# A change to a kernel

A Trainium2 kernel in Tile for eight cores. Each change is traced through the code before it is run; then its result is given, and at the end why.

## The inputs

From the reference program:

~~~python
kernel_name = 'mk_seq_postln_d1_jaxref_r4_aea2b0'
~~~

The reference program's inputs, by name, type and shape, before any split over the cores:

~~~text
L0_attn_x: bfloat16 [8, 512, 256]
L0_attn_w_down_q: bfloat16 [128, 256]
L0_attn_w_down_kv: bfloat16 [128, 256]
L0_attn_w_up_q: bfloat16 [1024, 128]
L0_attn_w_up_k: bfloat16 [1024, 128]
L0_attn_w_up_v: bfloat16 [1024, 128]
L0_attn_w_out: bfloat16 [256, 1024]
L0_attn_ln_scale: bfloat16 [256]
L0_attn_ln_bias: bfloat16 [256]
L0_ffn_w1_w: bfloat16 [1024, 256]
L0_ffn_w1_s: bfloat16 [1024]
L0_ffn_w2_w: bfloat16 [1024, 256]
L0_ffn_w2_s: bfloat16 [1024]
L0_ffn_h1_w: bfloat16 [1024, 1024]
L0_ffn_h1_s: bfloat16 [1024]
L0_ffn_h2_w: bfloat16 [1024, 1024]
L0_ffn_h2_s: bfloat16 [1024]
L0_ffn_w3_w: bfloat16 [256, 1024]
L0_ffn_w3_s: bfloat16 [256]
~~~

## The kernel

This version passes the check below.

~~~python
import numpy as np
import ml_dtypes
from contextlib import ExitStack
from concourse import mybir
BF = mybir.dt.bfloat16
FP16 = mybir.dt.float16
F32 = mybir.dt.float32
AF = mybir.ActivationFunctionType
OP = mybir.AluOpType
AX = mybir.AxisListType
CORES = ("core_a", "core_b", "hbm")
def input_shard_spec():
    return {
        "L0_attn_x": (CORES, None, None),
    }
def _tables():
    bf = ml_dtypes.bfloat16
    ident = np.eye(128, dtype=np.float32)
    sel = np.zeros((128, 128), np.float32)
    sel[0, :] = 1.0
    sel[64, :] = 1.0
    inv = 1.0 / 10000.0 ** (np.arange(0, 64, 2, dtype=np.float32) / 64)
    ang = np.outer(np.arange(512, dtype=np.float32), inv)
    full_c = np.concatenate([np.cos(ang), np.cos(ang)], -1)[:, ::2]
    full_s = np.concatenate([np.sin(ang), np.sin(ang)], -1)[:, ::2]
    freq = (np.arange(128) % 64) // 2
    cos = full_c.T[freq]
    sin = full_s.T[freq] * np.where(np.arange(128) % 2 == 0, -1.0, 1.0)[:, None]
    a = np.concatenate([ident, 2.0 * ident, sel], 1).astype(bf)
    b = np.concatenate([cos, sin, ident], 1).astype(np.float16)
    return a, b
def kernel(tc, ins, outs):
    nc = tc.nc
    out = outs[0]
    x = ins["L0_attn_x"]
    EPS = 1e-5
    tabA, tabB = _tables()
    tA = nc.inline_tensor(tabA, name="tabA")
    tB = nc.inline_tensor(tabB, name="tabB")
    ET = mybir.EngineType
    with ExitStack() as es:
        cst = es.enter_context(tc.sbuf_pool(name="cst", bufs=1))
        wk = es.enter_context(tc.sbuf_pool(name="wk", bufs=2))
        psx = es.enter_context(tc.psum_pool(name="psx", bufs=1))
        psum_stack = ExitStack()
        pse = psum_stack.enter_context(tc.psum_pool(name="pse", bufs=3))
        psv = psum_stack.enter_context(tc.psum_pool(name="psv", bufs=1))
        def etile(dt=F32):
            return pse.tile([128, 2, 512 if dt == F32 else 1024], dt, tag="e", name="e")
        def vtile(n=512, dt=F32):
            return psv.tile([128, n], dt, tag="v", name="v")
        def xtile(n=512, dt=F32):
            return psx.tile([128, n], dt, tag="x", name="x")
        consts = cst.tile([128, 384], BF, name="consts")
        ident, ident2, sel = [consts[:, i * 128:(i + 1) * 128] for i in range(3)]
        x_sb = cst.tile([128, 4, 256], BF, name="x_sb")
        tab = cst.tile([128, 1152], FP16, name="tab")
        cosT, sinT, ident16 = tab[:, 0:512], tab[:, 512:1024], tab[:, 1024:1152]
        wd = cst.tile([128, 2, 256], BF, name="wd")
        rowsL = cst.tile([4, 128], BF, name="rowsL")
        rows = cst.tile([32, 128], BF, name="rows")
        wT = {nm: cst.tile([128, 1024], BF, name="wT_" + nm) for nm in "qkv"}
        wTs = cst.tile([128, 2, 256], BF, name="wTs")
        wgO = cst.tile([128, 8, 256], BF, name="wgO")
        wgA = cst.tile([128, 2, 2, 1024], BF, name="wgA")
        wgB = cst.tile([128, 8, 8, 128], BF, name="wgB")
        wgC = cst.tile([128, 8, 8, 128], BF, name="wgC")
        wg3 = cst.tile([128, 8, 256], BF, name="wg3")
        s3 = cst.tile([128, 256], BF, name="s3")
        def row(ap):
            return ap.rearrange("(a b) -> a b", b=128)
        es.enter_context(tc.manual_schedule())
        x_r = x[0].rearrange("(c p) f -> p c f", p=128)
        nc.sync.dma_start(out=x_sb[:, 0:2], in_=x_r[:, 0:2])
        nc.sync.dma_start(out=x_sb[:, 2:4], in_=x_r[:, 2:4])
        nc.scalar.dma_start(out=wd[:, 0, :], in_=ins["L0_attn_w_down_q"][:, :])
        nc.sync.dma_start(out=consts[:], in_=tA[:, :])
        nc.scalar.dma_start(out=wd[:, 1, :], in_=ins["L0_attn_w_down_kv"][:, :])
        nc.sync.dma_start(out=rowsL[0:2, :], in_=row(ins["L0_attn_ln_scale"][:]))
        nc.scalar.dma_start(out=tab[:, 1024:1152], in_=tB[:, 1024:1152])
        nc.sync.dma_start(out=rowsL[2:4, :], in_=row(ins["L0_attn_ln_bias"][:]))
        for nm in "qkv":
            nc.sync.dma_start_transpose(out=wT[nm][:], in_=ins["L0_attn_w_up_" + nm][:, :])
        for i, nm in enumerate(["w1_s", "w2_s", "h1_s", "h2_s"]):
            nc.sync.dma_start(out=rows[8 * i:8 * i + 8, :], in_=row(ins["L0_ffn_" + nm][:]))
        nc.sync.dma_start(out=s3[:], in_=ins["L0_ffn_w3_s"][:].rearrange("(o f) -> o f", o=1).broadcast_to([128, 256]))
        def load_wide(dst, nm):
            for i in range(2):
                yield lambda i=i: nc.sync.dma_start_transpose(
                    out=dst[:, 4 * i:4 * i + 4, :], in_=ins[nm][:, i * 512:(i + 1) * 512])
        def load_rows(dst, nm):
            for i in range(2):
                yield lambda i=i: nc.sync.dma_start_transpose(
                    out=dst[:, :, i * 512:(i + 1) * 512], in_=ins[nm][i * 512:(i + 1) * 512, :])
        def load_blocks(dst, nm):
            for o in range(8):
                yield lambda o=o: nc.sync.dma_start_transpose(
                    out=dst[:, o], in_=ins[nm][o * 128:(o + 1) * 128, :])
        loads = [*load_wide(wgO, "L0_attn_w_out"), *load_rows(wgA[:, 0], "L0_ffn_w1_w"),
                 *load_rows(wgA[:, 1], "L0_ffn_w2_w"), *load_wide(wg3, "L0_ffn_w3_w"),
                 *load_blocks(wgB, "L0_ffn_h1_w"), *load_blocks(wgC, "L0_ffn_h2_w")]
        def load(n):
            for f in loads[:n]:
                f()
            del loads[:n]
        every = [cst.tile([128, 8, n * 256], BF, name=f"every{i}") for i, n in enumerate((2, 1, 1))]
        def gather(dst, src, sem):
            inc = cc.remote_dma_broadcast_einops(dst, src, remote_sem=sem, repeat="R p f -> S p R f")
            cc.wait_inc(sem, inc, acquire=[dst])
        warm = cst.tile([128, 512], BF, name="warm")
        nc.vector.memset(warm[:], 0.0)
        mhalf = cst.tile([128, 4], F32, name="mhalf")
        nc.gpsimd.memset(mhalf[:], -0.5)
        one4 = cst.tile([128, 4], F32, name="one4")
        nc.gpsimd.memset(one4[:], 1.0)
        nc.gpsimd.tensor_tensor(one4[:], one4[:], mhalf[:], op=OP.pow)
        mts = [cst.tile([128, 512], BF, name=f"mt{i}") for i in range(2)]
        for m in mts:
            nc.gpsimd.memset(m[:], 0.0)
        v_sb = cst.tile([128, 4, 16, 65], BF, name="v_sb")
        nc.gpsimd.memset(v_sb[:, :, :, 64:65], 1.0)
        def rstd_of(mv, n, tag):
            t = wk.tile([128, n], F32, tag="ve" + tag, name="ve")
            nc.gpsimd.tensor_scalar(t[:], mv, EPS, None, op0=OP.add)
            r = wk.tile([128, n], F32, tag="rs" + tag, name="rs")
            nc.gpsimd.tensor_tensor(r[:], t[:], mhalf[:, 0:n], op=OP.pow)
            return r
        st = cst.tile([128, 4, 6], F32, name="st")
        mv = cst.tile([128, 4, 2], F32, name="mv")
        rs = []
        for hf in range(2):
            for c in (2 * hf, 2 * hf + 1):
                nc.vector.bn_stats(st[:, c, :], x_sb[:, c, :])
            for c in (2 * hf, 2 * hf + 1):
                nc.vector.bn_aggr(mv[:, c, :], st[:, c, :])
            rs.append(rstd_of(mv[:, 2 * hf:2 * hf + 2, 1], 2, f"a{hf}"))
        wps = etile()
        def warm_pe(n):
            for _ in range(n):
                nc.tensor.matmul(wps[:, 0, :], warm[:, 0:128], warm[:], start=True, stop=True)
        warm_pe(8)
        wdT = cst.tile([128, 2, 2, 128], BF, name="wdT")
        scl = cst.tile([128, 4], F32, name="scl")
        pt = vtile(1024, BF)
        for a in range(2):
            for b in range(2):
                o = (a * 2 + b) * 128
                nc.tensor.transpose(pt[:, o:o + 128], wd[:, a, b * 128:(b + 1) * 128], ident)
        nc.tensor.transpose(pt[:, 512:516], rowsL[:], ident[0:4, 0:4])
        nc.scalar.copy(wdT[:].rearrange("p a b f -> p (a b f)"), pt[:, 0:512])
        nc.scalar.copy(scl[:], pt[:, 512:516])
        nc.scalar.dma_start(out=tab[:, 0:1024], in_=tB[:, 0:1024])
        warm_pe(3)
        xh = cst.tile([128, 4, 256], FP16, name="xh")
        for c in range(4):
            nc.vector.tensor_scalar(xh[:, c, :], x_sb[:, c, :], mv[:, c, 0:1], rs[c // 2][:, c % 2:c % 2 + 1],
                                    op0=OP.subtract, op1=OP.mult)
        def up_swap(i):
            src = wT["qk"[i]][:, 0:256].rearrange("p (j e) -> p j e", e=2)
            dst = wTs[:, i, :].rearrange("p (j e) -> p j e", e=2)
            for e in range(2):
                nc.gpsimd.tensor_copy(dst[:, :, 1 - e], src[:, :, e])
        ph = [xtile(512, FP16), etile(FP16)[:, 0, 0:512]]
        for c in range(4):
            for d in range(2):
                nc.tensor.transpose(ph[d][:, c * 128:(c + 1) * 128], xh[:, c, d * 128:(d + 1) * 128], ident16)
        up_swap(0)
        up_swap(1)
        hT = cst.tile([128, 2, 512], FP16, name="hT")
        nc.scalar.activation(hT[:, 0, :], ph[0], AF.Identity, scale=scl[:, 0:1], bias=scl[:, 2:3])
        nc.vector.tensor_scalar(hT[:, 1, :], ph[1], scl[:, 1:2], scl[:, 3:4], op0=OP.mult, op1=OP.add)
        cT = [cst.tile([128, 512], FP16, name=f"cT{a}") for a in range(2)]
        pc = [xtile(), vtile()]
        for a in range(2):
            for d in range(2):
                nc.tensor.matmul(pc[a][:], wdT[:, a, d, :], hT[:, d, :], start=d == 0, stop=d == 1)
        nc.vector.tensor_scalar(cT[0][:], pc[0][:], 0.125, None, op0=OP.mult)
        nc.scalar.copy(cT[1][:], pc[1][:])
        qkr = [cst.tile([128, 2, 512], FP16, name=f"r{p}") for p in range(8)]
        cb = cosT.unsqueeze(1).broadcast_to([128, 2, 512])
        sb = sinT.unsqueeze(1).broadcast_to([128, 2, 512])
        AB = {}
        def proj(p, i, ps, swapped=False):
            nm = ("q", "k")[i]
            w = wTs[:, i, p * 128:(p + 1) * 128] if swapped else wT[nm][:, p * 128:(p + 1) * 128]
            nc.tensor.matmul(ps, w, cT[i][:], start=True, stop=True)
        def ab_tiles(p):
            AB[p] = [wk.tile([128, 2, 512], FP16, tag=t, name=t) for t in ("A", "B", "t1", "t2")]
        def stage_P(p, i, ps):
            if i == 0:
                ab_tiles(p)
            A, B = AB[p][0:2]
            proj(p, i, ps)
            nc.scalar.copy(A[:, i, :], ps)
            if i == 1:
                for e in range(2):
                    nc.sync.dma_start(out=B[e:128:2], in_=A[1 - e:128:2])
        def rope_t1(p):
            (nc.vector if p in (1, 2, 3, 5) else nc.gpsimd).tensor_tensor(AB[p][2][:], AB[p][0][:], cb, op=OP.mult)
        def rope_r(p):
            A, B, t1, t2 = AB[p]
            nc.gpsimd.tensor_tensor(t2[:], B[:], sb, op=OP.mult)
            nc.gpsimd.tensor_tensor(qkr[p][:], t1[:], t2[:], op=OP.add)
        load(3)
        ab_tiles(0)
        A, B, t1, t2 = AB[0]
        pAq, pBq, pAk, pBk = etile(), etile(), etile(), vtile()
        proj(0, 0, pAq[:, 0, :])
        proj(0, 0, pBq[:, 0, :], True)
        proj(0, 1, pAk[:, 0, :])
        proj(0, 1, pBk[:], True)
        nc.scalar.copy(A[:, 1, :], pAk[:, 0, :])
        nc.scalar.copy(B[:, 1, :], pBk[:])
        nc.vector.tensor_tensor(t1[:, 0, :], pAq[:, 0, :], cosT, op=OP.mult)
        nc.vector.tensor_tensor(t2[:, 0, :], pBq[:, 0, :], sinT, op=OP.mult)
        nc.vector.tensor_tensor(qkr[0][:, 0, :], t1[:, 0, :], t2[:, 0, :], op=OP.add)
        nc.vector.tensor_tensor(t1[:, 1, :], A[:, 1, :], cosT, op=OP.mult)
        nc.vector.tensor_tensor(t2[:, 1, :], B[:, 1, :], sinT, op=OP.mult)
        nc.vector.tensor_tensor(qkr[0][:, 1, :], t1[:, 1, :], t2[:, 1, :], op=OP.add)
        ab_tiles(1)
        pA, pB = etile(), etile()
        for i in range(2):
            proj(1, i, pA[:, i, :])
        for i in range(2):
            proj(1, i, pB[:, i, :], True)
        nc.scalar.copy(AB[1][0][:].rearrange("p a b -> p (a b)"), pA[:].rearrange("p a b -> p (a b)"))
        nc.scalar.copy(AB[1][1][:].rearrange("p a b -> p (a b)"), pB[:].rearrange("p a b -> p (a b)"))
        DIRECT = (0,)
        mxs = {}
        def stage_M(p, c):
            r = qkr[p]
            s = etile()
            for h in range(2):
                nc.tensor.matmul(s[:, h, :], r[h * 64:(h + 1) * 64, 0, c:512:4],
                                 r[h * 64:(h + 1) * 64, 1, :], start=True, stop=True)
            if c == 0:
                mxs[p] = wk.tile([128, 2, 4], BF, tag="mx", name="mx")
            nc.vector.tensor_reduce(mxs[p][:, :, c], s[:], axis=AX.X, op=OP.max, negate=True)
        def stage_MT(p):
            if p in DIRECT:
                return
            for h in range(2):
                nc.sync.dma_start(out=mts[p % 2][64 * h:64 * h + 1, :].rearrange("o (p c) -> o p c", c=4),
                                  in_=mxs[p][:, h, :])
        pTs = {}
        def stage_X(p, c):
            r = qkr[p]
            s = etile()
            for h in range(2):
                nc.tensor.matmul(s[:, h, :], r[h * 64:(h + 1) * 64, 0, c * 128:(c + 1) * 128],
                                 r[h * 64:(h + 1) * 64, 1, :], start=True, stop=True)
            mx = wk.tile([128, 2], F32, tag="mxd", bufs=3, name="mxd")
            nc.vector.tensor_reduce(mx[:], s[:], axis=AX.X, op=OP.max, negate=True)
            if c == 0:
                pTs[p] = wk.tile([128, 2, 4, 512], BF, tag="pT", bufs=3, name="pT")[:]
            def ex():
                pr = wk.tile([128, 2, 512], BF, tag="pr", bufs=4, name="pr")
                for h in range(2):
                    nc.scalar.activation(pr[:, h, :], s[:, h, :], AF.Exp, bias=mx[:, h:h + 1])
                nc.sync.dma_start_transpose(
                    out=pTs[p].rearrange("p h k q -> p (h k) q")[:, :, c * 128:(c + 1) * 128],
                    in_=pr[:].rearrange("p h k -> p (h k)"))
                if c == 3:
                    pTs[p] = pTs[p].rearrange("p h k q -> p k h q")
            return ex
        def stage_E(p, c, defer=False):
            r = qkr[p]
            if c == 0:
                pTs[p] = wk.tile([128, 4, 2, 512], BF, tag="pT", bufs=3, name="pT")[:]
            pT = pTs[p]
            ss = etile()
            for h in range(2):
                nc.tensor.matmul(ss[:, h, :], r[h * 64:(h + 1) * 64, 1, c * 128:(c + 1) * 128],
                                 r[h * 64:(h + 1) * 64, 0, :], start=True, stop=False)
            for h in range(2):
                nc.tensor.matmul(ss[:, h, :], sel[h * 64:(h + 1) * 64, :],
                                 mts[p % 2][h * 64:(h + 1) * 64, :], start=False, stop=True)
            def ex():
                nc.scalar.activation(pT[:, c], ss[:], AF.Exp)
            if defer:
                return ex
            ex()
        at = cst.tile([128, 4, 1024], BF, name="at")
        atT = cst.tile([128, 8, 512], BF, name="atT")
        avs = {}
        def stage_V(p, i):
            h, half = i // 2, i % 2
            hh = 2 * p + h
            if half == 0:
                avs[hh] = vtile()
            av = avs[hh][:, 0:260].rearrange("p (c f) -> p c f", c=4)
            for c in (2 * half, 2 * half + 1):
                for k in range(4):
                    nc.tensor.matmul(av[:, c, :], pTs[p][:, k, h, c * 128:(c + 1) * 128],
                                     v_sb[:, k, hh, :], start=k == 0, stop=k == 3)
        def stage_N(p, h):
            hh = 2 * p + h
            av = avs[hh][:, 0:260].rearrange("p (c f) -> p c f", c=4)
            rc = wk.tile([128, 4, 1], F32, tag="rc", name="rc")
            nc.vector.reciprocal(rc[:], av[:, :, 64:65])
            nc.vector.tensor_tensor(at[:, :, hh * 64:(hh + 1) * 64], av[:, :, 0:64],
                                    rc[:].broadcast_to([128, 4, 64]), op=OP.mult)
        def stage_AT(p):
            pa = xtile(512, BF)
            for c in range(4):
                nc.tensor.transpose(pa[:, c * 128:(c + 1) * 128], at[:, c, p * 128:(p + 1) * 128], ident)
            nc.scalar.copy(atT[:, p, :], pa[:])
        sclF = cst.tile([128, 32], F32, name="sclF")
        def share_rows():
            p = xtile(64, BF)
            nc.tensor.transpose(p[:, 0:32], rows[:], ident[0:32, 0:32])
            nc.scalar.copy(sclF[:], p[:, 0:32])
        def v_proj(c):
            for hf in range(2):
                p = (xtile if hf else vtile)()
                nc.tensor.matmul(p[:], cT[1][:, c * 128:(c + 1) * 128], wT["v"][:, hf * 512:(hf + 1) * 512],
                                 start=True, stop=True)
                nc.scalar.copy(v_sb[:, c, hf * 8:(hf + 1) * 8, 0:64], p[:].rearrange("p (h f) -> p h f", h=8))
        stage_P(2, 0, xtile()[:])
        stage_P(2, 1, vtile()[:])
        rope_t1(1)
        rope_r(1)
        x0 = [stage_X(0, c) for c in range(3)]
        stage_P(3, 0, xtile()[:])
        stage_P(3, 1, vtile()[:])
        x0[0]()
        x0.append(stage_X(0, 3))
        for f in x0[1:]:
            f()
        rope_t1(2)
        rope_r(2)
        v_proj(0)
        stage_M(1, 0)
        stage_M(1, 1)
        stage_M(1, 2)
        v_proj(1)
        stage_M(1, 3)
        stage_MT(1)
        rope_t1(3)
        rope_r(3)
        v_proj(2)
        v_proj(3)
        stage_M(2, 0)
        stage_P(4, 0, vtile()[:])
        stage_P(4, 1, xtile()[:])
        rope_t1(4)
        rope_r(4)
        stage_M(2, 1)
        share_rows()
        def P(p, i):
            return lambda: stage_P(p, i, xtile()[:])
        def rope(p):
            rope_t1(p)
            rope_r(p)
        def AT(p):
            return lambda: stage_AT(p)
        misc = {
            (1, 0): P(5, 0), (1, 1): P(5, 1), (1, 2): P(6, 0), (1, 3): P(6, 1),
            (2, 0): P(7, 0), (2, 1): AT(0), (2, 3): P(7, 1),
            (3, 1): AT(1), (4, 1): AT(2), (5, 1): AT(3), (6, 1): AT(4), (7, 1): AT(5),
        }
        t1s = {(1, 2): 5, (2, 2): 6, (3, 2): 7}
        yo, rs2 = {}, {}
        def out_proj(c, js):
            if 0 in js:
                yo[c] = xtile(256)[:] if c == 0 else ftile(tag="f")[:]
                nc.tensor.matmul(yo[c], ident2, x_sb[:, c, :], start=True, stop=False)
            for j in js:
                nc.tensor.matmul(yo[c], atT[:, j, c * 128:(c + 1) * 128], wgO[:, j, :],
                                 start=False, stop=j == 7)
        seq = [(p, c) for p in range(8) for c in range(4)]
        for p in range(1, 8):
            for i in range(4):
                s = 4 * p + i
                ex = None
                if s + 6 < len(seq):
                    ex = (stage_X if seq[s + 6][0] in DIRECT else stage_M)(*seq[s + 6])
                if p not in DIRECT:
                    stage_E(p, i)
                if ex:
                    ex()
                if i == 1 and p < 7:
                    stage_MT(p + 1)
                if i != 1:
                    load(1)
                if (p, i) in t1s:
                    rope(t1s[(p, i)])
                stage_V(p - 1, i)
                if i % 2 == 1:
                    stage_N(p - 1, i // 2)
                f = misc.get((p, i))
                if f:
                    f()
        nc.gpsimd.tensor_tensor(wg3[:], wg3[:], s3[:].unsqueeze(1).broadcast_to([128, 8, 256]), op=OP.mult)
        out_proj(0, range(6))
        psum_stack.close()
        psf = es.enter_context(tc.psum_pool(name="psf", bufs=4))
        pss = es.enter_context(tc.psum_pool(name="pss", bufs=3))
        turn = [0]
        def ftile(n=256, dt=F32, tag=None):
            if tag is None:
                tag = "fsfsfsf"[turn[0] % 7]
                turn[0] += 1
            return (psf if tag == "f" else pss).tile([128, n], dt, tag=tag, name=tag)
        cc = es.enter_context(tc.collective(
            replica_groups=[list(range(8))],
            shared_outs=[e[:] for e in every], sems=3))
        epst = cst.tile([128, 1], F32, name="epst")
        nc.gpsimd.memset(epst[:], EPS)
        scr = cst.tile([128, 1], F32, name="scr")
        nc.scalar.activation(scr[:], epst[:], AF.Sqrt)
        def rstd_act(mv, n, tag):
            sd = cst.tile([128, n], F32, name="sd" + tag)
            nc.scalar.activation(sd[:], mv, AF.Sqrt, bias=epst[:], scale=1.0)
            return sd
        def rstd_inv(sd, n, tag):
            r = cst.tile([128, n], F32, name="ri" + tag)
            nc.vector.reciprocal(r[:], sd[:])
            return r
        x1 = cst.tile([128, 4, 256], BF, name="x1")
        x1T = cst.tile([128, 2, 512], BF, name="x1T")
        mv2 = cst.tile([128, 4, 2], F32, name="mv2")
        rc7 = cst.tile([128, 4, 2, 1], F32, name="rc7")
        def tail_V(c):
            pV = ftile(130, tag="s")
            for h in range(2):
                for k in range(4):
                    nc.tensor.matmul(pV[:, h * 65:(h + 1) * 65], pTs[7][:, k, h, c * 128:(c + 1) * 128],
                                     v_sb[:, k, 14 + h, :], start=k == 0, stop=k == 3)
            pVh = pV[:].rearrange("p (h f) -> p h f", h=2)
            nc.vector.reciprocal(rc7[:, c], pVh[:, :, 64:65])
            nc.vector.tensor_tensor(at[:, c, 896:1024].rearrange("p (h f) -> p h f", h=2),
                                    pVh[:, :, 0:64], rc7[:, c].broadcast_to([128, 2, 64]), op=OP.mult)
        def tail_T(c, eng):
            pa = ftile(128, BF, tag="s")
            nc.tensor.transpose(pa[:], at[:, c, 896:1024], ident)
            eng(atT[:, 7, c * 128:(c + 1) * 128], pa[:])
        def ln_stats(c):
            s = wk.tile([128, 6], F32, tag="st2", name="st2")
            nc.vector.bn_stats(s[:], yo[c])
            nc.vector.bn_aggr(mv2[:, c, :], s[:])
        def ln_apply(c):
            nc.vector.tensor_scalar(x1[:, c, :], yo[c], mv2[:, c, 0:1], rs2[c // 2][:, c % 2:c % 2 + 1],
                                    op0=OP.subtract, op1=OP.mult)
        def x1_T(c, eng):
            px = ftile(256, BF, tag="s")
            for d in range(2):
                nc.tensor.transpose(px[:, d * 128:(d + 1) * 128], x1[:, c, d * 128:(d + 1) * 128], ident)
            eng(x1T[:, :, c * 128:(c + 1) * 128], px[:].rearrange("p (d f) -> p d f", d=2))
        tail_V(0)
        tail_V(1)
        pa = ftile(512, BF, tag="s")
        for c in range(4):
            nc.tensor.transpose(pa[:, c * 128:(c + 1) * 128], at[:, c, 768:896], ident)
        nc.vector.tensor_copy(atT[:, 6, :], pa[:])
        out_proj(1, range(6))
        tail_T(0, nc.vector.tensor_copy)
        tail_T(1, nc.vector.tensor_copy)
        tail_V(2)
        tail_V(3)
        out_proj(0, [6, 7])
        ln_stats(0)
        out_proj(1, [6, 7])
        ln_stats(1)
        tail_T(2, nc.scalar.copy)
        tail_T(3, nc.scalar.copy)
        sd2 = rstd_act(mv2[:, 0:2, 1], 2, "b")
        nc.scalar.activation(scr[:], epst[:], AF.Silu)
        rs2[0] = rstd_inv(sd2, 2, "b")
        ln_apply(0)
        ln_apply(1)
        out_proj(2, range(8))
        x1_T(0, nc.vector.tensor_copy)
        x1_T(1, nc.vector.tensor_copy)
        out_proj(3, range(8))
        ln_stats(2)
        ln_stats(3)
        rs2[1] = rstd_of(mv2[:, 2:4, 1], 2, "b")
        s1v, s2v, h1v, h2v = [sclF[:, 8 * i:8 * i + 8] for i in range(4)]
        G = wk.tile([128, 8, 512], BF, tag="pT", bufs=3, name="G")
        H1 = wk.tile([128, 8, 512], BF, tag="pT", bufs=3, name="H1")
        H2 = G
        mv3 = cst.tile([128, 4, 2], F32, name="mv3")
        y = cst.tile([128, 4, 256], BF, name="y")
        def hs(t):
            return slice(t * 256, t * 256 + 256)
        def ffn_G(t, o):
            pp = [ftile(), ftile()]
            for j in range(2):
                for d in range(2):
                    nc.tensor.matmul(pp[j][:], wgA[:, j, d, o * 128:(o + 1) * 128],
                                     x1T[:, d, hs(t)], start=d == 0, stop=d == 1)
            sa = wk.tile([128, 256], BF, tag="sa", name="sa")
            nc.scalar.activation(sa[:], pp[0][:], AF.Silu, scale=s1v[:, o:o + 1])
            nc.vector.scalar_tensor_tensor(G[:, o, hs(t)], pp[1][:], s2v[:, o:o + 1], sa[:],
                                           op0=OP.mult, op1=OP.mult)
        def ffn_H(a, b, src, dst, wg, sv):
            n = b - a
            def mm(pp, o, ks):
                for k in ks:
                    nc.tensor.matmul(pp[:, 0:n], wg[:, o, k, :], src[:, k, a:b],
                                     start=k == 0, stop=k == 7)
            def ev(pp, o):
                nc.scalar.activation(dst[:, o, a:b], pp[:, 0:n], AF.Gelu, scale=sv[:, o:o + 1])
            pps = [ftile() for _ in range(4)]
            for o in range(4):
                mm(pps[o], o, range(7))
            for o in range(4):
                mm(pps[o], o, [7])
                ev(pps[o], o)
            for o in range(4, 8):
                pp = ftile()
                mm(pp, o, range(8))
                ev(pp, o)
        yps, rs3 = {}, {}
        def ffn_w3(c):
            yt = ftile()
            yp = yt[:]
            nc.tensor.matmul(yp, ident, x1[:, c, :], start=True, stop=False)
            for k in range(8):
                nc.tensor.matmul(yp, H2[:, k, c * 128:(c + 1) * 128], wg3[:, k, :], start=False, stop=k == 7)
            yps[c] = yt
        def fin_stats(c, act=False):
            s = wk.tile([128, 6], F32, tag="st2", name="st2")
            nc.vector.bn_stats(s[:], yps[c][:])
            nc.vector.bn_aggr(mv3[:, c, :], s[:])
            if act:
                rs3[c] = rstd_inv(rstd_act(mv3[:, c, 1:2], 1, "t"), 1, "t")
            else:
                rs3[c] = rstd_of(mv3[:, c, 1:2], 1, "c")
        def fin_y(c):
            nc.vector.tensor_scalar(y[:, c, :], yps[c][:], mv3[:, c, 0:1], rs3[c][:], op0=OP.subtract, op1=OP.mult)
        def fin_out(i, c0, n):
            gather(every[i][:], y[:, c0:c0 + n, :].rearrange("p c f -> p (c f)"), cc.sems[i])
            for c in range(n):
                nc.sync.dma_start(out=out[:, (c0 + c) * 128:(c0 + c + 1) * 128, :].rearrange("r p f -> p r f"),
                                  in_=every[i][:, :, c * 256:(c + 1) * 256])
        for o in range(8):
            ffn_G(0, o)
        ln_apply(2)
        ln_apply(3)
        ffn_H(0, 256, G, H1, wgB, h1v)
        x1_T(2, nc.vector.tensor_copy)
        x1_T(3, nc.vector.tensor_copy)
        ffn_H(0, 256, H1, H2, wgC, h2v)
        ffn_G(1, 0)
        ffn_G(1, 1)
        ffn_w3(0)
        fin_stats(0)
        for o in range(2, 8):
            ffn_G(1, o)
        fin_y(0)
        ffn_w3(1)
        fin_stats(1)
        fin_y(1)
        fin_out(0, 0, 2)
        ffn_H(256, 384, G, H1, wgB, h1v)
        ffn_H(256, 384, H1, H2, wgC, h2v)
        ffn_w3(2)
        fin_stats(2)
        fin_y(2)
        fin_out(1, 2, 1)
        ffn_H(384, 512, G, H1, wgB, h1v)
        ffn_H(384, 512, H1, H2, wgC, h2v)
        nc.scalar.activation(scr[:], epst[:], AF.Sqrt)
        ffn_w3(3)
        fin_stats(3, act=True)
        fin_y(3)
        fin_out(2, 3, 1)
~~~

## The check

Each version is built for the chip and then run in the instruction-level simulator with its race detector on. The run must end, and the outputs must be finite and agree with the reference within bounds. A version can fail by a data race, a semaphore race, a deadlock, NaN or inf, wrong values, a read of memory that it has not written, or a refusal by the build. The simulator fills memory that was never written with NaN and refuses most reads of bytes that still belong to an earlier tile. Tile gives a tile its slot at its first write; tiles of one tag take their slots in the order in which the code first writes them, while other ready work may be reordered; a deadlock over slots is found when the kernel is built.

## Change 1, to the kernel above

~~~diff
--- before.py
+++ after.py
@@ -51,6 +51,10 @@
             return psv.tile([128, n], dt, tag="v", name="v")
         def xtile(n=512, dt=F32):
             return psx.tile([128, n], dt, tag="x", name="x")
+        flip = [0]
+        def btile(n=512, dt=F32):
+            flip[0] ^= 1
+            return (xtile if flip[0] else vtile)(n, dt)
         consts = cst.tile([128, 384], BF, name="consts")
         ident, ident2, sel = [consts[:, i * 128:(i + 1) * 128] for i in range(3)]
         x_sb = cst.tile([128, 4, 256], BF, name="x_sb")
@@ -287,7 +291,7 @@
             h, half = i // 2, i % 2
             hh = 2 * p + h
             if half == 0:
-                avs[hh] = vtile()
+                avs[hh] = btile()
             av = avs[hh][:, 0:260].rearrange("p (c f) -> p c f", c=4)
             for c in (2 * half, 2 * half + 1):
                 for k in range(4):
@@ -298,10 +302,12 @@
             av = avs[hh][:, 0:260].rearrange("p (c f) -> p c f", c=4)
             rc = wk.tile([128, 4, 1], F32, tag="rc", name="rc")
             nc.vector.reciprocal(rc[:], av[:, :, 64:65])
-            nc.vector.tensor_tensor(at[:, :, hh * 64:(hh + 1) * 64], av[:, :, 0:64],
-                                    rc[:].broadcast_to([128, 4, 64]), op=OP.mult)
+            def mult():
+                nc.vector.tensor_tensor(at[:, :, hh * 64:(hh + 1) * 64], av[:, :, 0:64],
+                                        rc[:].broadcast_to([128, 4, 64]), op=OP.mult)
+            return mult
         def stage_AT(p):
-            pa = xtile(512, BF)
+            pa = btile(512, BF)
             for c in range(4):
                 nc.tensor.transpose(pa[:, c * 128:(c + 1) * 128], at[:, c, p * 128:(p + 1) * 128], ident)
             nc.scalar.copy(atT[:, p, :], pa[:])
@@ -345,10 +351,9 @@
         stage_P(4, 1, xtile()[:])
         rope_t1(4)
         rope_r(4)
-        stage_M(2, 1)
         share_rows()
         def P(p, i):
-            return lambda: stage_P(p, i, xtile()[:])
+            return lambda: stage_P(p, i, btile()[:])
         def rope(p):
             rope_t1(p)
             rope_r(p)
@@ -369,28 +374,34 @@
                 nc.tensor.matmul(yo[c], atT[:, j, c * 128:(c + 1) * 128], wgO[:, j, :],
                                  start=False, stop=j == 7)
         seq = [(p, c) for p in range(8) for c in range(4)]
+        LEAD = 5
+        norm = None
         for p in range(1, 8):
             for i in range(4):
                 s = 4 * p + i
                 ex = None
-                if s + 6 < len(seq):
-                    ex = (stage_X if seq[s + 6][0] in DIRECT else stage_M)(*seq[s + 6])
+                if s + LEAD < len(seq):
+                    ex = (stage_X if seq[s + LEAD][0] in DIRECT else stage_M)(*seq[s + LEAD])
+                if norm:
+                    norm()
+                    norm = None
                 if p not in DIRECT:
                     stage_E(p, i)
                 if ex:
                     ex()
-                if i == 1 and p < 7:
+                if i == 2 and p < 7:
                     stage_MT(p + 1)
-                if i != 1:
+                if i != 2:
                     load(1)
                 if (p, i) in t1s:
                     rope(t1s[(p, i)])
                 stage_V(p - 1, i)
                 if i % 2 == 1:
-                    stage_N(p - 1, i // 2)
+                    norm = stage_N(p - 1, i // 2)
                 f = misc.get((p, i))
                 if f:
                     f()
+        norm()
         nc.gpsimd.tensor_tensor(wg3[:], wg3[:], s3[:].unsqueeze(1).broadcast_to([128, 8, 256]), op=OP.mult)
         out_proj(0, range(6))
         psum_stack.close()
~~~

### Trace

1. The hunks, in order.
 - `btile`: new helper that alternates `xtile` (pool `psx`, tag "x", bufs=1) and `vtile` (pool `psv`, tag "v", bufs=1). `flip` starts at 0, so the first call gives x.
 - `stage_V`: `avs[hh]` moves from tag v to `btile`.
 - `stage_N`: the reciprocal still issues at once; the multiply into `at` becomes a returned closure `mult`.
 - `stage_AT`: `pa` moves from tag x to `btile`.
 - Prelude: `stage_M(2, 1)` removed.
 - `P`: its PSUM tile moves from tag x to `btile`.
 - Loop: lead 6 becomes 5; the pending `norm()` runs after the next trip's `stage_M` and before its `stage_E`; `stage_MT` moves from i==1 to i==2; `load(1)` skips i==2 instead of i==1; a final `norm()` follows the loop.

2. Lead and coverage of the max. Does every (p, c) still get its `stage_M`? The prelude does (1,0..3) and (2,0). The first trip is p=1, i=0, s=4, so `seq[9]` = (2,1), which is the removed call. The middle trip s=17 gives `seq[22]` = (5,2). The last issuing trip is s=26, giving `seq[31]` = (7,3). No chunk is lost or doubled.

3. `stage_MT(p + 1)` at i==2. At s=4p+2 the trip issues `seq[4p+7]` = (p+1, 3), so all four columns of `mxs[p+1]` are written before the DMA is issued. The first reader is `stage_E(p+1, 0)`, two trips later in the code. `mts[(p+1)%2]` was last read by `stage_E(p-1, 3)`, earlier in the code. Tag "mx" has two slots: mx for p+2 is first written at i=3, after `stage_MT(p+1)` was issued, and takes the slot of mx for p, whose DMA came a whole p earlier. Nothing circular there.

4. Loads. The list has 2+2+2+2+8+8 = 24 entries; `load(3)` takes three and the loop takes 3 x 7 = 21. All 24 are issued.

5. Data order for the deferred multiply. Pair 0 is heads 0 and 1: their multiplies are issued at (1,2) and (2,0). `AT(0)` sits at (2,1), after both. For `AT(5)` at (7,1), the head 11 multiply is issued at (7,0). Pair 6 ends with the `norm()` after the loop, before the tail transposes of `at[:, c, 768:896]`. The values are present in time. Tag "rc" has two slots and each multiply is issued before the next reciprocal, so it is not pressed.

6. Which slot does each `btile` call take? By hand from the start of the loop:
 - (1,0): `stage_V(0, 0)` sets `avs[0]`: x. Then misc `P(5,0)`: v.
 - (1,1): `stage_V(0, 1)` continues on `avs[0]`, x. `norm = stage_N(0, 0)` issues only the reciprocal. Then misc `P(5,1)`: flip becomes 1 again, so x.
 `psx` has one slot for tag x. At this point `avs[0]` holds it, and its last reader, `mult`, has not yet been issued.

7. Can the slot come free before `P(5,1)` must write? `P(5,1)` begins with `proj`, a TensorE matmul into that x tile. A slot is released only after all accessors of the old tile, and `mult` reads `av[:, :, 0:64]`. So the matmul of `P(5,1)` must wait for `mult` on VectorE.

8. Where is `mult` on VectorE? Trip (1,2), s=6, first runs `stage_M(*seq[11])` = (2,3): two TensorE matmuls into an e tile, then `nc.vector.tensor_reduce(mxs[p][:, :, c], s[:], ...)`. Only then comes `norm()`. So VectorE holds the reduce ahead of `mult`. The reduce waits for the two `stage_M` matmuls. On TensorE those stand behind the `P(5,1)` matmul, which stands behind the slot.

9. The cycle is therefore: `P(5,1)` matmul -> release of `avs[0]` -> `mult` -> in VectorE order, the `tensor_reduce` of (2,3) -> its matmuls -> in TensorE order, the `P(5,1)` matmul. The Trainium skill states that MATMULs start and complete in program order and that the VectorE queue is strict FIFO, so at run time neither engine can step round its blocked head.

10. Could the builder break it by issuing `mult` before the reduce? `mult` has no data dependence on that reduce, so a free reordering would do it. But `es.enter_context(tc.manual_schedule())` is in force from before the first DMA, and the kernel's hand-placed order reads as the issue order. The body of `manual_schedule` is not printed, which leaves some doubt.

11. Is it a single accident? (1,2): `avs[1]` takes v, `P(6,0)` takes x. (1,3): `P(6,1)` takes v while the head 1 multiply is pending until (2,0), behind the reduce of (3,1). That is the same knot. (2,0): `avs[2]` takes x, `P(7,0)` takes v; (2,1): `AT(0)` takes x, the same knot again. (2,2): `avs[3]` takes v and (2,3): `P(7,1)` takes x, which is clean. At (3,0) `avs[4]` takes v, after the `avs[3]` multiply was issued in that trip, and at (3,1) `AT(1)` takes x: clean. The alternation works with one misc tile per head and fails with two.

12. The end of the loop: `yo[0] = xtile(256)` comes after the final `norm()`, so whichever bank the last `av` holds, its reader is issued first. `psum_stack.close()` also follows it. Operands are legal: each `btile` is at most one 2 KiB bank, and the new readers are VectorE and ScalarE.

13. Weighing: lead, maxima, loads and data order hold. The first fault met is the slot cycle at (1,1), present on every trip through the code in issue order: one x slot is wanted by `P(5,1)` while the deferred multiply that would free it lies behind work that needs `P(5,1)` to go first. The forecast is a deadlock, most likely found at the build; a scheduler that hoists `mult` past the reduce would let it pass.

Verdict before the run: it deadlocks (chance of passing: 10 in 100).

### Result

The version deadlocked.

~~~text
concourse.bass_interp.DeadlockException: Deadlock detected!
Tile x_463 (needed by I-464, InstMatmult from kernel.py::190) is waiting for a slot of tag 'x' (without tag= or offset=, a tile's tag is its name) of pool 'psx' (bufs=1); all of that tag's slots are held by x_426.
If the tiles on a line above must be live at the same time, raise bufs= for their tag or give some of them another tag.
Core 0, ins I-465, InstTensorCopy from kernel.py::198 deadlocked waiting for instruction I-464, InstMatmult from kernel.py::190 to complete in instruction I-465
Core 0, ins I-466, InstDMACopy from kernel.py::201 deadlocked waiting for instruction I-465, InstTensorCopy from kernel.py::198 to complete in instruction I-466
Core 0, ins I-467, InstDMACopy from kernel.py::201 deadlocked waiting for instruction I-465, InstTensorCopy from kernel.py::198 to complete in instruction I-467
Core 0, ins I-467, InstDMACopy from kernel.py::201 deadlocked waiting for instruction I-466, InstDMACopy from kernel.py::201 to start in instruction I-467
Core 0, ins I-469, InstMatmult from kernel.py::238 deadlocked waiting for instruction I-464, InstMatmult from kernel.py::190 to start in instruction I-469
Core 0, ins I-470, InstMatmult from kernel.py::238 deadlocked waiting for instruction I-469, InstMatmult from kernel.py::238 to start in instruction I-470
Core 0, ins I-471, InstTensorReduce from kernel.py::242 deadlocked waiting for instruction I-470, InstMatmult from kernel.py::238 to complete in instruction I-471
Core 0, ins I-471, InstTensorReduce from kernel.py::242 deadlocked waiting for instruction I-469, InstMatmult from kernel.py::238 to complete in instruction I-471
Core 0, ins I-472, InstTensorTensor from kernel.py::306 deadlocked waiting for instruction I-471, InstTensorReduce from kernel.py::242 to start in instruction I-472
Core 0, ins I-474, InstMatmult from kernel.py::277 deadlocked waiting for instruction I-469, InstMatmult from /
~~~

## Trying a fix

Steps 6 to 9 found it: x_463 is `P(5,1)`'s tile, first written by I-464; holder x_426 is `avs[0]`, whose `mult`, I-472, stands behind reduce I-471. Loop misc tiles must avoid the pending head's bank; only `stage_V` should flip. This also mends (1,3) and (2,1).

~~~diff
--- before.py
+++ after.py
@@ -56,4 +56,6 @@
             flip[0] ^= 1
             return (xtile if flip[0] else vtile)(n, dt)
+        def mtile(n=512, dt=F32):
+            return (vtile if flip[0] else xtile)(n, dt)
         consts = cst.tile([128, 384], BF, name="consts")
         ident, ident2, sel = [consts[:, i * 128:(i + 1) * 128] for i in range(3)]
@@ -308,5 +310,5 @@
             return mult
         def stage_AT(p):
-            pa = btile(512, BF)
+            pa = mtile(512, BF)
             for c in range(4):
                 nc.tensor.transpose(pa[:, c * 128:(c + 1) * 128], at[:, c, p * 128:(p + 1) * 128], ident)
@@ -354,5 +356,5 @@
         share_rows()
         def P(p, i):
-            return lambda: stage_P(p, i, btile()[:])
+            return lambda: stage_P(p, i, mtile()[:])
         def rope(p):
             rope_t1(p)
~~~

Even heads now take x and odd heads v, while `P` and `AT` take the other bank. Its previous head's multiply was issued before the current head began, so every slot waits only on earlier code. Two misc tiles in one head share a bank, but each is emptied by its own `nc.scalar.copy`. Counts of banks stay the same. The remaining risk is a later fault hidden by the deadlock; rechecking `mx`, `rc`, `pT` and the rope tiles shows none. Chance of passing: 93 in 100.

The patched version passed the check.

The pass confirms that the slot cycle is gone at (1,1) and at the like places (1,3) and (2,1), and that the patched version has no other fault that the check finds; it was not run on a chip. The patch cures the fault and keeps the deferred multiply and the lead of 5. It gives up spreading the misc tiles of one head over both banks: `P(5,1)` now waits for the copy out of `P(5,0)`'s tile.

## Why change 1 failed

The deciding rule is Tile's release rule: a slot frees only after all accessors of its tile, and the deferred `mult` is one of them. The message shows that x_426 still holds the slot and that the multiply, I-472, waits for the reduce, I-471, to start; it does not print which accessor of x_426 is outstanding, and that comes from the code. Before the change, `avs` sat on tag v and the loop's misc tiles on tag x, and `stage_N` issued the multiply at once, so no misc tile asked for a bank with a reader still to be issued.

On a chip. The build stops while the instructions are being ordered, so no program exists and nothing reaches a chip.

The trace in hindsight. The trace reached the real cause. Steps 6 to 9 decided it and hold: the call count, then the order of the multiply behind the reduce.

Step 10 rested on the unprinted body of `manual_schedule`. The message settles that doubt for this place: the multiply waits for the reduce to start, so it was not hoisted. The further knots of step 11, at (1,3) and (2,1), were never reached in the failing version. By hand the patched version lacks them: `P(6,1)` takes x beside `avs[1]` on v, and `AT(0)` takes v beside `avs[2]` on x.

To carry over. When a change defers the last reader of a PSUM tile and hands out single-slot tags by alternation, list the tile calls in order and look for one that asks for a held slot before that reader is issued. It deadlocks if the reader stands, by engine order or by data, behind the write that asks, as `mult` does here through the reduce; a reader that can still run frees the slot. Count the calls from the held tile's own call to that reader, since the second misc tile of a head returns to the held bank.
